# A change to a kernel

A Trainium2 kernel in raw Bass. Each change is traced through the code before it is run; then its result is given, and at the end why.

## The inputs

The reference program's inputs, by name, type and shape:

~~~text
x: float32 [3125, 256]
src: int32 [50000]
dst: int32 [50000]
L0_gnn_weight: float32 [256, 256]
L0_gnn_attn_l: float32 [4, 64]
L0_gnn_attn_r: float32 [4, 64]
L0_ffn_attention_mask: float32 [8, 1, 1, 128]
L0_ffn_wr: float32 [256, 1]
L0_ffn_br: float32 [1]
L0_ffn_w1: float32 [256, 1024]
L0_ffn_b1: float32 [1024]
L0_ffn_w2: float32 [1024, 256]
L0_ffn_b2: float32 [256]
L1_gnn_W: float32 [256, 256]
L1_gnn_b: float32 [256]
L1_ffn_W_fx: float32 [256, 512]
L1_ffn_b_fx: float32 [512]
L1_ffn_W_x: float32 [256, 512]
L1_ffn_b_x: float32 [512]
L1_ffn_W_slice: float32 [64, 64]
L1_ffn_b_slice: float32 [64]
L1_ffn_W_q: float32 [64, 64]
L1_ffn_W_k: float32 [64, 64]
L1_ffn_W_v: float32 [64, 64]
L1_ffn_W_out: float32 [512, 256]
L1_ffn_b_out: float32 [256]
L1_ffn_temperature: float32 [1, 8, 1, 1]
L2_gnn_W: float32 [256, 256]
L2_gnn_b: float32 [256]
L2_ffn_router_w: float32 [8, 256]
L2_ffn_w1: float32 [8, 256, 256]
L2_ffn_b1: float32 [8, 256]
L2_ffn_w2: float32 [8, 256, 256]
L2_ffn_b2: float32 [8, 256]
L3_gnn_W: float32 [256, 8, 32]
L3_gnn_att_src: float32 [8, 32]
L3_gnn_att_dst: float32 [8, 32]
L3_gnn_bias: float32 [256]
L3_ffn_Wr: float32 [256, 8]
L3_ffn_br: float32 [8]
L3_ffn_W1: float32 [8, 256, 512]
L3_ffn_b1: float32 [8, 512]
L3_ffn_W2: float32 [8, 512, 256]
L3_ffn_b2: float32 [8, 256]
L3_ffn_gamma: float32 [256]
L3_ffn_beta: float32 [256]
~~~

## The kernel

This version passes the check below. Parts that the changes do not touch are left out, as marked.

~~~python
import concourse.bass as bass
from concourse import mybir
from contextlib import ExitStack
F32 = mybir.dt.float32
I32 = mybir.dt.int32
BF16 = mybir.dt.bfloat16
ALU = mybir.AluOpType
ACT = mybir.ActivationFunctionType
AX = mybir.AxisListType
ds = bass.ds
P = 128
D = 256
# ... lines 13 to 15 left out
NT = (N_NODES + P - 1) // P
REST = N_NODES - (NT - 1) * P
CH = 5
NC = NT // CH
# ... lines 20 to 31 stand in the diff
S_GROUPS = SLOTS // GRP
LN_EPS = 1e-5
KSEL = 1561
CAP3 = float(-(-N_NODES * 5 // 4 // 8))
ORDER = ("g0", "f0", "g1", "t1", "g2", "m2", "g3", "f3", "n3")
GNNS = ("g0", "g1", "g2", "g3")
BIG_NUM = 3.0e38
AHEAD = 5
def tiles_before(st):
    return NT * ORDER.index(st)
def groups_at(q):
    return (T_GROUPS - q + TG - 1) // TG
def rows_before(st):
    return NT * GNNS.index(st)
class Chain:
    def __init__(self, sem):
        self.sem, self.done, self.turn = sem, 0, 0
    def mark(self, ins):
        ins.then_inc(self.sem, 1)
        self.done += 1
    def sync(self, eng):
        eng.wait_ge(self.sem, self.turn + self.done)
    def step(self, eng, ins):
        self.mark(ins)
        self.sync(eng)
# ... lines 57 to 61 left out
def build(nc, a, out):
    ctx = ExitStack()
    with ctx:
# ... lines 65 to 67 left out
        def sem(name):
            if name not in sems:
                sems[name] = ctx.enter_context(nc.semaphore(name))
            return sems[name]
        X = sb("X", [P, NT * D])
        ACC = sb("ACC", [P, NT * ROW])
        BIG = sb("BIG", [P, 12800])
# ... lines 75 to 79 left out
        SW = sb("SW", [P, CH * 512])
        OH = sb("OH", [P, 2 * GRP * P])
# ... lines 82 to 102 left out
        DINV = sb("DINV", [P, NT])
        DEG = sb("DEG", [P, NT])
        SMALL = sb("SMALL", [P, 6 * 200])
        IDN = sb("IDN", [P, 2 * NT], I32)
        SLI = sb("SLI", [P, 4], I32)
        SLF = sb("SLF", [P, 16])
        TMP = sb("TMP", [P, 2 * ROW])
        COEF = sb("COEF", [P, NT])
        CSTB = sb("CSTB", [P, 13 * D])
# ... lines 112 to 120 stand in the diff
        RANKROW = BIG[:, 5120:5120 + NT * P]
        JUNK = BIG[:, 5120 + NT * P:5120 + 2 * NT * P]
        HT = BIG[:, 0:8 * CW]
        dst2 = SW[:, 0:ET].bitcast(I32)
        dlo = SW[:, ET:2 * ET].bitcast(I32)
        dhi = SW[:, 2 * ET:3 * ET].bitcast(I32)
        dlob = SW[:, 3 * ET:3 * ET + ET // 2].bitcast(BF16)
        dhib = SW[:, 4 * ET:4 * ET + ET // 2].bitcast(BF16)
# ... lines 129 to 131 left out
        ob = OH[:, 0:HB * P].bitcast(BF16)
        oa = TMP[:, 0:HB * NT].bitcast(BF16)
        slot_src = SW[:, 0:512].bitcast(I32)
        slot_dst = SW[:, 512:1024].bitcast(I32)
        slot_srcf = SW[:, 1024:1536]
        slot_dstf = SW[:, 1536:2048]
        ADS = SMALL[:, 0:200]
        def tile(buf, t, w=D, stride=D):
            return buf[:, ds(t * stride, w)]
# ... lines 141 to 166 left out
        line = Chain(sem("dve_line"))
# ... lines 168 to 171 left out
        def turns(eng, body):
            with eng.Fori(0, TURNS - 1) as i:
# ... lines 174 to 181 left out
        def _(sp):
# ... lines 183 to 187 left out
            with nc.allow_non_contiguous_dma(reason="edge index columns"):
# ... lines 189 to 196 left out
            def store_table(st):
                for c in range(NC):
                    sp.wait_ge(sem("rows"), rows_before(st) + AHEAD + (c + 1) * CH)
                    sp.dma_start(table[c * CW:(c + 1) * CW, :].rearrange("(t p) c -> p t c", p=P),
# ... lines 201 to 206 stand in the diff
                sp.dma_start(B1[:, 0:8], a["L0_ffn_b1"].rearrange("(b p) -> p b", p=P)).then_inc(sem("ld_f0"), 16)
            sp.dma_start(CSTB[:, 2 * D:3 * D], a["L0_ffn_b2"].partition_broadcast(P)).then_inc(sem("ld_f0"), 16)
            sp.dma_start(CSTB[:, 3 * D:4 * D], a["L0_ffn_wr"].rearrange("a b -> (a b)").partition_broadcast(P)).then_inc(sem("ld_f0"), 16)
            sp.dma_start(SLF[:, 15:16], a["L0_ffn_br"].partition_broadcast(P)).then_inc(sem("ld_f0"), 16)
# ... lines 211 to 213 left out
            sp.dma_start(RANKROW, wtab.rearrange("a b -> (a b)").partition_broadcast(P)).then_inc(sem("f0_rankrow"), 16)
            for n, name in ((4, "L1_gnn_b"), (5, "L2_gnn_b"), (6, "L3_gnn_bias"), (7, "L3_ffn_gamma"), (8, "L3_ffn_beta")):
# ... lines 216 to 222 stand in the diff
            for n, name in enumerate(("W_slice", "W_q", "W_k", "W_v")):
                sp.dma_start(WB[0:64, 64 * n:64 * n + 64], a["L1_ffn_" + name]).then_inc(sem("ld_t1"), 16)
# ... lines 225 to 230 left out
            sp.dma_start(BSL, a["L1_ffn_b_slice"].partition_broadcast(P)).then_inc(sem("ld_t1"), 16)
            sp.wait_ge(sem("t1_mout"), 1)
# ... lines 233 to 239 stand in the diff
            with nc.allow_non_contiguous_dma(reason="bias columns"):
                sp.dma_start(B1[:, :].rearrange("p (e b) -> p e b", e=8), a["L2_ffn_b1"].rearrange("e (b p) -> p e b", p=P)).then_inc(sem("ld_m2"), 16)
# ... lines 242 to 247 left out
            sp.wait_ge(sem("a2_mm"), BODY + SLOTS)
            sp.dma_start(CSTB[:, 0:D], a["L3_gnn_att_src"].rearrange("h d -> (h d)").partition_broadcast(P)).then_inc(sem("ld_wg"), 16)
            sp.dma_start(CSTB[:, D:2 * D], a["L3_gnn_att_dst"].rearrange("h d -> (h d)").partition_broadcast(P)).then_inc(sem("ld_wg"), 16)
            store_table("g3")
# ... lines 252 to 254 left out
            e = [sp.value_load(CHOSEN[0:1, k:k + 1], min_val=0, max_val=7) for k in range(2)]
            one = lambda name, k: a[name][ds(e[k], 1)]
# ... lines 257 to 265 left out
            for c in range(NC):
                sp.wait_ge(sem("finished"), c + 1)
                full = min(CH, NT - 1 - c * CH)
                sp.dma_start(out[c * CW:c * CW + full * P, :].rearrange("(t p) c -> p t c", p=P),
# ... lines 270 to 273 left out
        def _(g):
# ... lines 275 to 286 left out
            g.indirect_dma_start(out=BIG[:, 0:D], out_offset=None, in_=a["x"],
                                 in_offset=bass.IndirectOffsetOnAxis(ap=IDX[:, :], axis=0)).then_inc(sem("first_gather"), 16)
            g.wait_ge(sem("first_gather"), 16)
            g.wait_ge(sem("table_stored"), 16 * NC)
            g.wait_ge(sem("ld_idn"), 32)
            for t in range(NT):
                g.indirect_dma_start(out=BIG[:, t * ROW:(t + 1) * ROW], out_offset=None, in_=table,
                                     in_offset=bass.IndirectOffsetOnAxis(ap=IDN[:, t:t + 1], axis=0)).then_inc(sem("g0_gathered"), 16)
                g.indirect_dma_start(out=ACC[:, t * ROW:(t + 1) * ROW], out_offset=None, in_=table,
                                     in_offset=bass.IndirectOffsetOnAxis(ap=IDN[:, NT + t:NT + t + 1], axis=0)).then_inc(sem("g0_gathered"), 16)
            g.wait_ge(sem("slot_tile"), 1)
            for k in range(4):
                g.indirect_dma_start(out=slot_src[:, k * P:(k + 1) * P], out_offset=None, in_=a["src"].rearrange("(t e) -> t e", e=P),
                                     in_offset=bass.IndirectOffsetOnAxis(ap=SLI[:, k:k + 1], axis=0)).then_inc(sem("ld_slots"), 16)
                g.indirect_dma_start(out=slot_dst[:, k * P:(k + 1) * P], out_offset=None, in_=a["dst"].rearrange("(t e) -> t e", e=P),
                                     in_offset=bass.IndirectOffsetOnAxis(ap=SLI[:, k:k + 1], axis=0)).then_inc(sem("ld_slots"), 16)
            def gather_slots(tb, st):
                g.wait_ge(sem("table_stored"), (GNNS.index(tb) + 1) * NC * 16)
                for n in range(SLOTS):
                    q = n // GRP % NG
                    if n % GRP == 0:
                        g.wait_ge(sem(f"{st}_mm"), BODY + n - 2 * GRP)
                    k = n % BODY
                    g.indirect_dma_start(out=G[:, k * ROW:(k + 1) * ROW], out_offset=None, in_=table,
                                         in_offset=bass.IndirectOffsetOnAxis(ap=SRCI[:, n:n + 1], axis=0)).then_inc(sem(f"{st}_in{q}"), 16)
            def gather_tiles(tb, st):
                g.wait_ge(sem("table_stored"), (GNNS.index(tb) + 1) * NC * 16)
# ... lines 314 to 323 stand in the diff
            g.wait_ge(sem("t1_fold"), 1)
            with g.Fori(0, NC) as c:
                for j in range(CH):
# ... lines 327 to 329 left out
                    g.tensor_tensor(WSUM, WSUM, SW[:, j * 512:(j + 1) * 512], ALU.add).then_inc(sem("t1_wsum"), 1)
            gather_tiles("g2", "a2")
            gather_slots("g3", "a3")
            with g.Fori(0, NC) as c:
                g.wait_ge(sem("a3_out"), c + 1)
                acc = ACC[:, ds(c * CH * ROW, CH * ROW)].rearrange("p (t c) -> p t c", c=ROW)[:, :, 0:D]
                g.tensor_tensor(acc, acc, CSTB[:, 6 * D:7 * D].unsqueeze(1).to_broadcast([P, CH, D]), ALU.add).then_inc(sem("a3_biased"), 1)
        @block.tensor
        def _(pe):
            pe.sem_inc(sem("tp"), AHEAD)
            pe.wait_ge(sem("cst"), 6)
            def turn(st, c, j):
# ... lines 342 to 344 left out
                for b in range(KB):
                    mm = pe.transpose(PB[j % 2][:, b * P:(b + 1) * P], XS[:, j * D + b * P:j * D + (b + 1) * P], IDENT[:, :])
# ... lines 347 to 352 stand in the diff
                        if at:
                            turn(st, *at)
# ... lines 355 to 360 stand in the diff
                        mm.then_inc(sem(f"{st}_mm"), 1)
                turn(st, 0, 0)
                turn(st, 0, 1)
                chunks(pe, body)
            hist = PB[7][:, 0:NT]
            def count(first, turns):
                with pe.Fori(0, turns) as i:
# ... lines 368 to 374 left out
            pe.sem_inc(sem("h_used"), 2)
# ... lines 376 to 378 left out
            project("g0", ROW)
# ... lines 380 to 384 left out
            for k in range(4):
                pe.transpose(PB[4][:, k * P:(k + 1) * P], slot_srcf[:, k * P:(k + 1) * P], IDENT[:, :])
                pe.transpose(PB[5][:, k * P:(k + 1) * P], slot_dstf[:, k * P:(k + 1) * P], IDENT[:, :])
                mm = pe.matmul(PB[6][0:1, k * P:(k + 1) * P], SLF[:, 4 + k:5 + k], IDENT[:, :], start=True, stop=True)
                pe.matmul(PB[3][0:1, k * P:(k + 1) * P], SLF[:, 8 + k:9 + k], IDENT[:, :], start=True, stop=True)
# ... lines 390 to 393 left out
            def ffn(st, w1, w2, ready1, ready2):
                pe.sem_inc(sem(f"{st}_hid"), AHEAD)
                def body(c, more):
                    pe.wait_ge(sem("xt"), tiles_before(st) + AHEAD + c * CH + CH)
                    pe.wait_ge(*ready1)
                    for h in range(8):
                        n = c * 8 + h
                        pe.wait_ge(sem(f"{st}_act"), AHEAD + n + 1 - 2)
                        for s in range(2):
                            for b in range(KB):
                                mm = pe.matmul(PB[2 + 2 * (h % 2) + s][:, 0:HALF], w1[:, b * 1024 + h * P:b * 1024 + (h + 1) * P],
                                               XT[:, b * CW + s * HALF:b * CW + (s + 1) * HALF], start=(b == 0), stop=(b == KB - 1))
                        mm.then_inc(sem(f"{st}_hid"), 1)
                    if more:
                        for j in range(CH):
                            turn(st, c + 1, j)
                    pe.wait_ge(sem(f"{st}_act"), AHEAD + c * 8 + 8)
                    pe.wait_ge(*ready2)
                    for j in range(CH):
                        n = c * CH + j
                        pe.wait_ge(sem(f"{st}_out"), AHEAD + n + 1 - (1 if j == 0 else 2))
                        for h in range(8):
                            mm = pe.matmul(PB[6 + j % 2][:, 0:D], HT[:, h * CW + j * P:h * CW + (j + 1) * P], w2[:, h * D:(h + 1) * D],
                                           start=(h == 0), stop=(h == 7))
                        mm.then_inc(sem(f"{st}_y"), 1)
# ... lines 419 to 426 left out
            def sum_slots(st, width):
                pe.sem_inc(sem(f"{st}_mm"), BODY)
                regs = [pe.alloc_register(f"{st}_tile{k}") for k in range(GRP)]
                def body(i, groups, tiles):
                    for q in range(groups):
                        n0 = (i * TG + q) * GRP
                        if q < tiles:
                            pe.wait_ge(sem(f"tiles_in{q}"), 16 * GRP * (i + 1 + (st == "a2") * groups_at(q)))
# ... lines 435 to 447 stand in the diff
            project("g1", D)
            sum_slots("a1", D)
            def slices(st):
                pe.wait_ge(sem("ld_t1"), 16 * 12)
                pe.wait_ge(sem("a1_acc"), BODY + SLOTS)
# ... lines 453 to 459 left out
                pe.sem_inc(sem(f"{st}_lg"), AHEAD)
                pe.sem_inc(sem(f"{st}_tok"), AHEAD)
# ... lines 462 to 464 left out
                def logits(c, j):
# ... lines 466 to 468 left out
                    for b in range(KB):
                        mm = pe.matmul(PB[2 + j % 2][:, :], XT[:, b * CW + j * P:b * CW + (j + 1) * P], WXS[:, b * 512:(b + 1) * 512],
                                       start=(b == 0), stop=(b == KB - 1))
                    mm.then_inc(sem(f"{st}_lg"), 1)
                def tokens(c, j):
                    n = c * CH + j
                    w = SW[:, j * 512:(j + 1) * 512]
# ... lines 476 to 482 left out
                def body(c, more):
                    for j in range(CH):
                        for k, part in ((2, lambda cc, jj: turn(st, cc, jj)), (1, logits)):
                            at = ahead(c, j, k, more)
                            if at:
                                part(*at)
                        tokens(c, j)
# ... lines 490 to 538 left out
            def experts(st):
                pe.sem_inc(sem(f"{st}_hid"), AHEAD)
# ... lines 541 to 586 left out
            def sum_attended(st):
                regs = [pe.alloc_register(f"{st}_win{k}") for k in range(GRP)]
# ... lines 589 to 606 left out
                pe.sem_inc(sem(f"{st}_mm"), BODY)
# ... lines 608 to 611 left out
                def body(i, end):
                    for q in range(NG):
                        g = i * NG + q
                        if q + 1 < end:
                            terms(g + 1, q + 1, (g + 1) * GRP)
                        pe.wait_ge(sem(f"{st}_scaled"), g + 1)
                        for k in range(GRP):
                            if k == 4 and q + 2 < end:
                                turned(g + 2, (q + 2) % NG, False)
                            n = i * BODY + q * GRP + k
                            pe.wait_ge(sem(f"{st}_acc"), BODY + n + 1 - 4)
                            pe.matmul(PB[k % 4][:, 0:ROW], OH4[:, (q * GRP + k) * P:(q * GRP + k + 1) * P],
                                      G[:, (q * GRP + k) * ROW:(q * GRP + k + 1) * ROW], start=True, stop=True).then_inc(sem(f"{st}_mm"), 1)
# ... lines 625 to 640 left out
            for b in range(KB):
                mm = pe.matmul(PB[3 + b][:, 0:P], OH[0:1, D + b * P:D + (b + 1) * P], ONES[0:1, :], start=True, stop=True)
# ... lines 643 to 645 left out
            for b in range(KB):
                mm = pe.matmul(PB[2][:, 0:8], OH[:, b * P:(b + 1) * P], WR[:, b * 8:b * 8 + 8], start=(b == 0), stop=(b == KB - 1))
# ... lines 648 to 650 left out
        def _(act):
            act.sem_inc(sem("xt"), AHEAD)
            def ln_root(st):
                act.wait_ge(sem("var"), ORDER.index(st) + 1)
                act.activation(T1[:, :], VAR[:, :], ACT.Sqrt).then_inc(sem("std"), 1)
            def to_xt(st, c, j):
                act.wait_ge(sem("tp"), tiles_before(st) + AHEAD + c * CH + j + 1)
                act.activation(XT[:, :].rearrange("p (b n) -> p b n", b=KB)[:, :, j * P:(j + 1) * P],
                               PB[j % 2][:, 0:D].rearrange("p (b n) -> p b n", b=KB), ACT.Copy).then_inc(sem("xt"), 1)
            def project(st):
                with act.Fori(0, NC) as c:
# ... lines 662 to 667 stand in the diff
                    act.activation(BIG[:, ds(t * D, D)], ACC[:, ds(t * ROW, D)], ACT.Relu, scale=DINV[:, ds(t, 1)]).then_inc(sem(f"{st}_relu"), 1)
            def ffn(st, func, root=None):
                act.sem_inc(sem(f"{st}_act"), AHEAD)
                def body(c, more, first=False):
                    for h in range(8):
                        act.wait_ge(sem(f"{st}_hid"), AHEAD + c * 8 + h + 1)
                        k = 2 + 2 * (h % 2)
                        for s in range(2):
                            ins = act.activation(HT[:, h * CW + s * HALF:h * CW + (s + 1) * HALF], PB[k + s][:, 0:HALF], func, bias=B1[:, h:h + 1])
                        ins.then_inc(sem(f"{st}_act"), 1)
                        if h == 1 and root and not first:
                            root(c - 1)
                    if more:
                        for j in range(CH):
                            to_xt(st, c + 1, j)
                for j in range(CH):
                    to_xt(st, 0, j)
                if root:
                    body(0, True, True)
                    with act.Fori(0, NC - 2) as i:
# ... lines 688 to 692 left out
            project("g0")
            act.wait_ge(sem("deg"), 1)
            act.activation(DINV[:, :], VAR[:, :], ACT.Sqrt).then_inc(sem("dinv"), 1)
            act.wait_ge(sem("g0_logit"), 1)
            act.activation(ADS[:, 0:4 * NT], ADS[:, 0:4 * NT], ACT.Exp).then_inc(sem("g0_exp"), 1)
            ln_root("f0")
            act.wait_ge(sem("f0_scoreP"), 1)
# ... lines 700 to 706 stand in the diff
                    act.wait_ge(sem(f"{st}_lg"), AHEAD + c * CH + j + 1 - CH)
                    to_xt(st, c, j)
                def exps(c, j):
                    w = SW[:, j * 512:(j + 1) * 512]
                    act.wait_ge(sem(f"{st}_sub"), c * CH + j + 1)
                    act.activation(w, w, ACT.Exp).then_inc(sem(f"{st}_exp"), 1)
                def body(c, more):
                    for j in range(CH):
                        for k, part in ((2, turned), (1, exps)):
                            at = ahead(c, j, k, more)
                            if at:
                                part(*at)
                        to_swt(st, c * CH + j)
# ... lines 720 to 724 left out
                act.activation(ATT, ATT, ACT.Exp, scale=0.125).then_inc(sem(f"{st}_exp2"), 1)
            def to_swt(st, n):
                act.wait_ge(sem(f"{st}_tok"), AHEAD + n + 1)
                act.activation(SWT.rearrange("p (b n) -> p b n", b=4)[:, :, ds(n * P, P)], PB[7][:, :].rearrange("p (b n) -> p b n", b=4),
                               ACT.Copy).then_inc(sem(f"{st}_swt"), 1)
            relus("a1")
# ... lines 731 to 737 stand in the diff
            act.sem_inc(sem(f"{st}_act"), AHEAD)
            def body(c, more):
                act.wait_ge(sem(f"{st}_sub"), c + 1)
                act.activation(COMB, COMB, ACT.Exp).then_inc(sem(f"{st}_exp"), 1)
                for h in range(16):
                    act.wait_ge(sem(f"{st}_hid"), AHEAD + c * 16 + h + 1)
                    for s in range(2):
                        ins = act.activation(HT[:, (h % 4) * CW + s * HALF:(h % 4) * CW + (s + 1) * HALF], PB[2 + 2 * (h % 2) + s][:, 0:HALF],
                                             ACT.Gelu, bias=B1[:, h:h + 1])
                    ins.then_inc(sem(f"{st}_act"), 1)
                if more:
                    for j in range(CH):
                        to_xt(st, c + 1, j)
            for j in range(CH):
                to_xt(st, 0, j)
            chunks(act, body)
            ln_root("g3")
            project("g3")
            st = "a3"
            act.sem_inc(sem(f"{st}_z"), 1)
            def copy_turned(g, r):
                for s in range(2):
                    act.wait_ge(sem(f"{st}_turned"), 2 * g + s + 1)
                    act.activation(OHT[:, (r * 2 + s) * 512:(r * 2 + s + 1) * 512], PB[4 + s][:, :], ACT.Copy).then_inc(sem(f"{st}_tpc"), 1)
# ... lines 762 to 768 left out
            def body(i, end):
                for q in range(NG):
                    g = i * NG + q
                    if q + 2 < end:
                        copy_turned(g + 2, q % 2)
                    if q + 1 < end:
                        exps(g + 1, (q + 1) % NG)
# ... lines 776 to 783 left out
            def root(c):
                act.wait_ge(sem("var"), ORDER.index("n3") + c + 1)
# ... lines 786 to 789 left out
        def _(v):
            v.sem_inc(sem("rows"), AHEAD)
# ... lines 792 to 825 left out
            def moments(st):
                v.wait_ge(sem("bn"), tiles_before(st) + NT)
                s6 = ST6[:, :].rearrange("p (t k) -> p k t", k=6)
                line.mark(v.tensor_tensor(T1[:, :], s6[:, 1, :], s6[:, 4, :], ALU.subtract))
                line.mark(v.tensor_tensor(MEAN[:, :], s6[:, 1, :], s6[:, 4, :], ALU.add))
                line.step(v, v.tensor_tensor(T2[:, :], s6[:, 2, :], s6[:, 5, :], ALU.add))
                line.step(v, v.tensor_tensor(T1[:, :], T1[:, :], T1[:, :], ALU.mult))
                line.mark(v.tensor_scalar(MEAN[:, :], MEAN[:, :], 0.5, None, ALU.mult))
                line.mark(v.tensor_scalar(T1[:, :], T1[:, :], 0.25, LN_EPS, ALU.mult, ALU.add))
                line.sync(v)
                v.scalar_tensor_tensor(VAR[:, :], T2[:, :], 1.0 / D, T1[:, :], ALU.mult, ALU.add).then_inc(sem("var"), 1)
                v.wait_ge(sem("std"), ORDER.index(st) + 1)
# ... lines 838 to 841 left out
            def ln_apply(st, c, j, keep):
                t = c * CH + j
                v.wait_ge(sem("tp"), tiles_before(st) + AHEAD + t + 1 - CH)
                v.tensor_scalar(XS[:, j * D:(j + 1) * D], tile(X, t), MEAN[:, ds(t, 1)], RSTD[:, ds(t, 1)],
                                ALU.subtract, ALU.mult).then_inc(sem("xs"), 1)
                if keep:
                    line.mark(v.tensor_scalar(tile(X, t), tile(X, t), ONEP[:, ds(t, 1)], NMR[:, ds(t, 1)], ALU.mult, ALU.add))
            def attention_columns(dst, left, right, w, done):
# ... lines 850 to 853 left out
                v.sem_inc(sem(done), 1)
            v.wait_ge(sem("ld_x"), 32)
            v.wait_ge(sem("x_padded"), 1)
            ln_stats("g0")
# ... lines 858 to 863 stand in the diff
                        at = ahead(c, j, 3, more)
                        if at:
                            ln_apply(st, *at, False)
                        t = c * CH + j
                        v.wait_ge(sem(f"{st}_mm"), AHEAD + t + 1)
                        if scaled:
                            ins = v.tensor_scalar(tile(ACC, t, width, ROW), PB[2 + j][:, 0:width], DINV[:, ds(t, 1)], None, ALU.mult)
                        else:
                            ins = v.tensor_copy(tile(ACC, t, min(width, ROW), ROW), PB[2 + j][:, 0:min(width, ROW)])
                            if width > ROW:
                                ins = v.tensor_copy(AD[:, ds(t * 8, 8)], PB[2 + j][:, ROW:width])
                        ins.then_inc(sem("rows"), 1)
                for j in range(3):
                    ln_apply(st, 0, j, False)
                chunks(v, body)
            project("g0", ROW, False)
# ... lines 880 to 894 left out
            line.step(v, v.tensor_tensor(le, rank, IOTAP[:, :].unsqueeze(2).to_broadcast([P, 4, NT - 1]), ALU.is_le))
            line.step(v, v.tensor_reduce(SLF[:, 0:4], le, AX.X, ALU.add))
# ... lines 897 to 908 stand in the diff
            line.mark(v.tensor_copy(slot_srcf, slot_src))
            line.step(v, v.tensor_copy(slot_dstf, slot_dst))
            for k in range(4):
                ins = v.tensor_scalar(slot_dstf[:, k * P:(k + 1) * P], slot_dstf[:, k * P:(k + 1) * P], SLF[:, k:k + 1], None, ALU.subtract)
# ... lines 913 to 928 left out
            line.step(v, v.tensor_tensor(al, heads(ACC[:, :])[:, :, D:D + 4], heads(BIG[:, 0:NT * ROW])[:, :, D + 4:D + 8], ALU.add))
# ... lines 930 to 932 left out
            v.tensor_tensor(al, al, T1[:, :].unsqueeze(2).to_broadcast([P, NT, 4]), ALU.subtract).then_inc(sem("g0_logit"), 1)
# ... lines 934 to 969 left out
            def coefficients(c):
                for t in range(c * CH, (c + 1) * CH):
                    score = NODE_SCORE[:, t:t + 1]
                    line.mark(v.tensor_scalar(JUNK[:, t * P:NT * P], RANKROW[:, t * P:NT * P], score, 0.0, ALU.is_gt, ALU.add, accum_out=SC[:, t:t + 1]))
                    if t:
                        line.mark(v.tensor_scalar(JUNK[:, 0:t * P], RANKROW[:, 0:t * P], score, 0.0, ALU.is_ge, ALU.add, accum_out=SC[:, NT + t:NT + t + 1]))
                    line.step(v, v.scalar_tensor_tensor(OH[:, 0:P], RANKROW[:, t * P:(t + 1) * P], score, LOWER[:, :], ALU.is_equal, ALU.mult,
# ... lines 977 to 980 left out
                line.step(v, v.tensor_scalar(T1[:, cs], T1[:, cs], float(KSEL), None, ALU.is_lt))
                line.step(v, v.tensor_tensor(COEF[:, cs], T1[:, cs], NODE_SCORE[:, cs], ALU.mult))
            v.sem_inc(sem("f0_out"), AHEAD)
            for j in range(CH):
                ln_apply("f0", 0, j, True)
            for c in range(NC):
                if c + 1 < NC:
                    for j in range(CH):
                        ln_apply("f0", c + 1, j, True)
# ... lines 990 to 997 left out
                    line.step(v, v.scalar_tensor_tensor(tile(X, t), TMP[:, (j % 2) * D:(j % 2 + 1) * D], COEF[:, t:t + 1], tile(X, t), ALU.mult, ALU.add))
                chunk_stats(c)
# ... lines 1000 to 1006 stand in the diff
                regs = [v.alloc_register(f"{st}_row{k}") for k in range(GRP)]
                def body(i, groups):
                    for q in range(groups):
                        n0 = (i * TG + q) * GRP
                        v.wait_ge(sem(f"{st}_mm"), BODY + n0)
                        onehot((q + 1) % 2, n0 + GRP)
                        v.load(regs, WROW[0:1, ds(n0, GRP)])
                        for k in range(GRP):
                            row = v.snap(regs[k], min_val=0, max_val=(NT - 1) * ROW)
                            v.wait_ge(sem(f"{st}_mm"), BODY + n0 + k + 1)
                            v.wait_ge(sem(f"{st}_acc"), BODY + n0 + k)
                            dst = ACC[:, ds(row, width)]
                            v.tensor_tensor(dst, dst, PB[k][:, 0:width], ALU.add).then_inc(sem(f"{st}_acc"), 1)
                with v.Fori(0, S_GROUPS // TG) as i:
                    body(i, TG)
                body(S_GROUPS // TG, S_GROUPS % TG)
                v.wait_ge(sem(f"{st}_acc"), BODY + SLOTS)
                for r in regs:
                    v.free_register(r)
# ... lines 1026 to 1032 stand in the diff
                line.step(v, v.tensor_tensor(T1[:, :], DEG[:, :], DINV[:, :], ALU.mult))
                with v.Fori(0, NC) as c:
                    line.enter(c, CH)
                    for j in range(CH):
                        t = c * CH + j
                        line.mark(v.scalar_tensor_tensor(tile(ACC, t, D, ROW), bias, T1[:, ds(t, 1)], tile(ACC, t, D, ROW), ALU.mult, ALU.add))
# ... lines 1039 to 1041 left out
                with v.Fori(0, NC) as c:
                    line.enter(c, 1)
                    v.wait_ge(sem(f"{sums}_relu"), (c + 1) * CH)
                    line.step(v, v.tensor_tensor(chunk(X, c), chunk(X, c), chunk(BIG, c), ALU.add))
                    chunk_stats(c)
                line.leave(NC, 1)
            gcn("g1", "a1", CSTB[:, 4 * D:5 * D])
# ... lines 1049 to 1051 left out
            line.mark(v.tensor_copy(BXR.rearrange("p (h n) -> p h n", h=8), BX.unsqueeze(2).to_broadcast([64, 8, P])))
            line.mark(v.memset(TMP[:, 0:512], 0.0))
            line.mark(v.memset(WSUM, 0.0))
# ... lines 1055 to 1060 left out
            line.mark(v.tensor_tensor(g8(WXS[:, 0:512]), g8(PB[0][:, :]), rt, ALU.mult))
# ... lines 1062 to 1065 left out
            v.sem_inc(sem(f"{st}_lgc"), AHEAD)
# ... lines 1067 to 1069 left out
            def shift(c, j):
# ... lines 1071 to 1077 left out
                v.tensor_tensor(g8(w), g8(w), SMALL[:, j * 8:j * 8 + 8].unsqueeze(2).to_broadcast([P, 8, 64]), ALU.subtract).then_inc(sem(f"{st}_sub"), 1)
            def normalise(c, j):
# ... lines 1080 to 1085 left out
                v.tensor_scalar(sm, sm, MASK[:, ds(n, 1)], None, ALU.mult).then_inc(sem(f"{st}_rs"), 1)
                v.wait_ge(sem(f"{st}_rs"), n + 1)
                v.tensor_tensor(g8(w), g8(w), sm.unsqueeze(2).to_broadcast([P, 8, 64]), ALU.mult).then_inc(sem(f"{st}_sw"), 1)
            def body(c, more):
                for j in range(CH):
                    at = ahead(c, j, 3, more)
                    if at:
                        apply(*at)
                    normalise(c, j)
                    at = ahead(c, j, 1, more)
                    if at:
                        shift(*at)
# ... lines 1098 to 1123 left out
            v.tensor_tensor(g8(ATT), g8(PB[5][0:64, :]), smb, ALU.subtract).then_inc(sem(f"{st}_sub2"), 1)
# ... lines 1125 to 1162 left out
            v.memset(ACC[:, 0:CH * D], 0.0).then_inc(sem(f"{st}_b2zero"), 1)
            moments(st)
            v.wait_ge(sem("ld_m2"), 16 * 9)
            v.sem_inc(sem(f"{st}_out"), AHEAD)
            v.sem_inc(sem(f"{st}_b2"), AHEAD)
# ... lines 1168 to 1175 left out
            def body(c, more):
                v.wait_ge(sem(f"{st}_logits"), c + 1)
                line.step(v, v.tensor_reduce(BEST, r8(PB[1][:, 0:8 * CH]), AX.X, ALU.max))
                v.tensor_tensor(r8(COMB), r8(PB[1][:, 0:8 * CH]), wide(BEST), ALU.subtract).then_inc(sem(f"{st}_sub"), 1)
# ... lines 1180 to 1208 left out
                for k in range(3):
                    w = min(512, CH * D - k * 512)
                    xx = X[:, ds(c * CH * D + k * 512, w)]
                    ins = v.tensor_tensor(xx, xx, PB[3 + k][:, 0:w], ALU.add)
# ... lines 1213 to 1226 left out
            v.wait_ge(sem("rows"), rows_before(st) + AHEAD + NT)
# ... lines 1228 to 1230 left out
            v.sem_inc(sem(f"{st}_umax"), 1)
# ... lines 1232 to 1241 left out
            v.wait_ge(sem("table_stored"), (GNNS.index(st) + 1) * NC * 16)
            line.step(v, v.memset(ACC[:, :], 0.0))
            st = "a3"
            v.sem_inc(sem(f"{st}_acc"), BODY)
            r8 = lambda buf: buf.rearrange("p (k h) -> p k h", h=8)
            def onehot(r, first):
                v.tensor_tensor(OH4[:, r * GRP * P:(r + 1) * GRP * P].rearrange("p (k n) -> p k n", k=GRP),
                                IOTA[:, :].unsqueeze(1).to_broadcast([P, GRP, P]),
                                DREL[:, ds(first, GRP)].unsqueeze(2).to_broadcast([P, GRP, P]), ALU.is_equal).then_inc(sem(f"{st}_oh"), 1)
            def logits(g, r, gathered):
                v.wait_ge(sem(f"{st}_in{r}"), gathered)
                v.wait_ge(sem(f"{st}_ad"), g + 1)
                rows = G[:, r * GRP * ROW:(r + 1) * GRP * ROW].rearrange("p (k c) -> p k c", c=ROW)
                terms = PB[6 + r % 2][:, 0:16 * GRP].rearrange("p (k c) -> p k c", c=16)
                z, low = r8(TMP[:, (r % 2) * 64:(r % 2 + 1) * 64]), r8(TMP[:, 128:192])
# ... lines 1257 to 1259 left out
                v.tensor_tensor(z, z, terms[:, :, 8:16], ALU.subtract).then_inc(sem(f"{st}_z"), 1)
            def scale(g, r, first, count):
                if first == 0:
                    v.wait_ge(sem(f"{st}_exp"), g + 1)
                for k in range(first, first + count):
                    row = G[:, (r * GRP + k) * ROW:(r * GRP + k + 1) * ROW]
                    chans = row[:, 0:D].rearrange("p (h d) -> p h d", h=8)
                    ins = v.tensor_tensor(chans, chans, row[:, D:D + 8].unsqueeze(2).to_broadcast([P, 8, 32]), ALU.mult)
# ... lines 1268 to 1273 left out
            regs = [v.alloc_register(f"{st}_row{k}") for k in range(GRP)]
            per = 3
            def body(i, end):
                for q in range(NG):
                    g = i * NG + q
                    n0 = i * BODY + q * GRP
                    v.wait_ge(sem(f"{st}_mm"), BODY + n0)
                    if q + 3 < end:
                        onehot((q + 3) % NG, n0 + 3 * GRP)
                    v.load(regs, WROW[0:1, ds(n0, GRP)])
                    for k in range(GRP):
                        if q + 1 == end:
                            pass
                        elif k == 2:
                            logits(g + 1, (q + 1) % NG, 16 * GRP * (i + 1 + (q + 1) // NG))
                        elif k > 3:
                            scale(g + 1, (q + 1) % NG, (k - 4) * 2, 2)
                        row = v.snap(regs[k], min_val=0, max_val=(NT - 1) * ROW)
                        v.wait_ge(sem(f"{st}_mm"), BODY + n0 + k + 1)
                        v.wait_ge(sem(f"{st}_acc"), BODY + n0 + k)
                        dst = ACC[:, ds(row, ROW)]
                        v.tensor_tensor(dst, dst, PB[k % 4][:, 0:ROW], ALU.add).then_inc(sem(f"{st}_acc"), 1)
# ... lines 1296 to 1300 left out
            v.wait_ge(sem(f"{st}_acc"), BODY + SLOTS)
# ... lines 1302 to 1310 left out
            def body(c, more):
                if more:
                    scaled_sums(c + 1)
                v.wait_ge(sem("a3_biased"), c + 1)
                line.step(v, v.scalar_tensor_tensor(chunk(X, c), chunk(ACC, c, D, ROW), 0.0, chunk(X, c), ALU.max, ALU.add))
                chunk_stats(c)
# ... lines 1317 to 1327 left out
            v.tensor_scalar(OH[0:1, D:2 * D], PB[0][0:1, 0:D], 1.0 / N_NODES, None, ALU.mult).then_inc(sem(f"{st}_mean_sb"), 1)
# ... lines 1329 to 1335 left out
            def softmax8(n):
                line.step(v, v.tensor_reduce(S1, R, AX.X, ALU.max))
                v.tensor_scalar(R, R, S1, None, ALU.subtract).then_inc(sem(f"{st}_sub"), 1)
# ... lines 1339 to 1357 left out
            v.tensor_scalar(SMALL[:, 48:49], B2_, B1_, None, ALU.subtract).then_inc(sem(f"{st}_sub"), 1)
# ... lines 1359 to 1371 left out
            v.sem_inc(sem(f"{st}_out"), AHEAD)
# ... lines 1373 to 1384 left out
            def finish(c):
                v.wait_ge(sem("std"), ORDER.index("n3") + c + 1)
# ... lines 1387 to 1396 left out
            def body(c, first, more):
                v.wait_ge(sem("xs"), tiles_before(st) + c * CH + CH)
                for j in range(CH):
                    line.mark(v.tensor_tensor(tile(ACC, c * CH + j, D, ROW), XS[:, j * D:(j + 1) * D], CSTB[:, 0:D], ALU.add))
                line.sync(v)
                if more:
                    for j in range(CH):
                        ln_apply(st, c + 1, j, False)
                if not first:
                    finish(c - 1)
                for j in range(CH):
                    t = c * CH + j
                    o = tile(ACC, t, D, ROW)
                    v.wait_ge(sem(f"{st}_y"), t + 1)
                    v.tensor_tensor(o, PB[6 + j % 2][:, 0:D], o, ALU.add).then_inc(sem(f"{st}_out"), 1)
                    v.wait_ge(sem(f"{st}_out"), AHEAD + t + 1)
                    v.bn_stats(tile(ST6, t, 6, 6), o).then_inc(sem("bn"), 1)
                out_moments(c)
# ... lines 1415 to 1443 left out
~~~

## The check

Each version is built for the chip and then run in the instruction-level simulator with its race detector on. The run must end, and the outputs must be finite and agree with the reference within bounds. A version can fail by a data race, a semaphore race, a deadlock, NaN or inf, wrong values, a read of memory that it has not written, or a refusal by the build. The simulator fills memory that was never written with NaN and refuses most reads of bytes that still belong to an earlier tile.

## Change 1, to the kernel above

~~~diff
--- before.py
+++ after.py
@@ -20,12 +20,13 @@
 CW = CH * P
 HALF = CW // 2
 ROW = 264
+W3 = 3 * D
 ET = 392
 SLOTS = 416
 GRP = 8
 NG = 4
 BODY = GRP * NG
-TG = 6
+TG = 4
 RING = TG * GRP
 TURNS = SLOTS // BODY
 T_GROUPS = ET // GRP
@@ -112,9 +113,13 @@
         B1 = sb("B1", [P, 16])
         PB = [ctx.enter_context(nc.psum_tensor(f"PB{i}", [P, 512], F32)) for i in range(8)]
         table = nc.dram_tensor("table", (NT * P, ROW), F32, kind="Internal").ap()
+        parts = nc.dram_tensor("parts", (NT * P, W3), BF16, kind="Internal").ap()
         wtab = nc.dram_tensor("wtab", (1, NT * P), F32, kind="Internal").ap()
         G = BIG[:, 0:BODY * ROW]
-        GT = BIG[:, 0:RING * ROW]
+        GT = BIG[:, 0:RING * W3 // 2].bitcast(BF16)
+        SPLIT = BIG[:, 0:NT * W3 // 2].bitcast(BF16)
+        REST1 = SW[:, 0:2 * D]
+        OHB = OH[:, 0:GRP * P].bitcast(BF16)
         TSRC = CSTB[:, 0:ET + GRP].bitcast(I32)
         tile_src = SW[:, 2048:2560].bitcast(I32)
         tile_srcf = SW[:, 0:512]
@@ -201,6 +206,12 @@
                                  ACC[:, c * CH * ROW:(c + 1) * CH * ROW].rearrange("p (t c) -> p t c", c=ROW)).then_inc(sem("table_stored"), 16)
                     sp.wait_ge(sem("table_stored"), (GNNS.index(st) * NC + c + 1) * 16)
             store_table("g0")
+            def store_parts(st):
+                for c in range(NC):
+                    sp.wait_ge(sem(f"{st}_lo"), (c + 1) * CH)
+                    sp.dma_start(parts[c * CW:(c + 1) * CW, :].rearrange("(t p) c -> p t c", p=P),
+                                 SPLIT[:, c * CH * W3:(c + 1) * CH * W3].rearrange("p (t c) -> p t c", c=W3)).then_inc(sem("table_stored"), 16)
+                    sp.wait_ge(sem("table_stored"), (GNNS.index(st) * NC + c + 1) * 16)
             sp.dma_start(WA[:, 0:KB * 1024].rearrange("p (b c) -> p b c", b=KB), a["L0_ffn_w1"].rearrange("(b p) c -> p b c", p=P)).then_inc(sem("ld_f0"), 16)
             sp.dma_start(WB[:, 0:8 * D].rearrange("p (b c) -> p b c", b=8), a["L0_ffn_w2"].rearrange("(b p) c -> p b c", p=P)).then_inc(sem("ld_f0"), 16)
             with nc.allow_non_contiguous_dma(reason="bias columns"):
@@ -216,7 +227,7 @@
                 sp.dma_start(CSTB[:, n * D:(n + 1) * D], a[name].partition_broadcast(P)).then_inc(sem("ld_bias"), 16)
             sp.wait_ge(sem("g0_mm"), AHEAD + NT)
             sp.dma_start(wg[:, :, 0:D], a["L1_gnn_W"].rearrange("(b p) c -> p b c", p=P)).then_inc(sem("ld_wg"), 16)
-            store_table("g1")
+            store_parts("g1")
             sp.wait_ge(sem("f0_y"), NT)
             sp.dma_start(WA[:, 1024:2048].rearrange("p (b c) -> p b c", b=KB), a["L1_ffn_W_fx"].rearrange("(b p) c -> p b c", p=P)).then_inc(sem("ld_t1"), 16)
             sp.dma_start(WA[0:64, 2048:4096].rearrange("p (h c) -> p h c", h=8), a["L1_ffn_W_xT"].rearrange("(h p) c -> p h c", p=64)).then_inc(sem("ld_t1"), 16)
@@ -233,7 +244,7 @@
             sp.dma_start(MM[64:P, :], MO).then_inc(sem("t1_moved"), 16)
             sp.wait_ge(sem("g1_mm"), AHEAD + NT)
             sp.dma_start(wg[:, :, 0:D], a["L2_gnn_W"].rearrange("(b p) c -> p b c", p=P)).then_inc(sem("ld_wg"), 16)
-            store_table("g2")
+            store_parts("g2")
             sp.wait_ge(sem("t1_out"), NT)
             sp.dma_start(WA[:, :].rearrange("p (e b c) -> p e b c", e=8, b=KB), a["L2_ffn_w1"].rearrange("e (b p) c -> p e b c", p=P)).then_inc(sem("ld_m2"), 16)
             sp.dma_start(WB[:, :].rearrange("p (e b c) -> p e b c", e=8, b=KB), a["L2_ffn_w2"].rearrange("e (b p) c -> p e b c", p=P)).then_inc(sem("ld_m2"), 16)
@@ -314,10 +325,10 @@
                 g.wait_ge(sem("slots_ready"), 1)
                 for n in range(ET):
                     q = n // GRP % TG
-                    if n % GRP == 0:
-                        g.wait_ge(sem(f"{st}_mm"), BODY + n - 2 * GRP)
+                    if n % 4 == 0:
+                        g.wait_ge(sem(f"{st}_mm"), BODY + n - 4)
                     k = n % RING
-                    g.indirect_dma_start(out=GT[:, k * ROW:(k + 1) * ROW], out_offset=None, in_=table,
+                    g.indirect_dma_start(out=GT[:, k * W3:(k + 1) * W3], out_offset=None, in_=parts,
                                          in_offset=bass.IndirectOffsetOnAxis(ap=TSRC[:, n:n + 1], axis=0)).then_inc(sem(f"tiles_in{q}"), 16)
             gather_tiles("g1", "a1")
             g.sem_inc(sem("t1_wsum"), AHEAD)
@@ -347,6 +358,8 @@
                 mm.then_inc(sem("tp"), 1)
             def project(st, width):
                 pe.sem_inc(sem(f"{st}_mm"), AHEAD)
+                if st in ("g1", "g2"):
+                    pe.sem_inc(sem(f"{st}_hi"), AHEAD)
                 def body(c, more):
                     for j in range(CH):
                         at = ahead(c, j, 2, more)
@@ -355,6 +368,8 @@
                         n = c * CH + j
                         pe.wait_ge(sem("xt"), tiles_before(st) + AHEAD + n + 1)
                         pe.wait_ge(sem("rows"), rows_before(st) + AHEAD + n + 1 - CH)
+                        if st in ("g1", "g2"):
+                            pe.wait_ge(sem(f"{st}_hi"), AHEAD + n + 1 - CH)
                         for b in range(KB):
                             mm = pe.matmul(PB[2 + j][:, 0:width], XT[:, b * CW + j * P:b * CW + (j + 1) * P],
                                            WG[:, b * GW:b * GW + width], start=(b == 0), stop=(b == KB - 1))
@@ -435,13 +450,17 @@
                         pe.wait_ge(sem(f"{st}_oh"), i * TG + q + 1)
                         pe.load(regs, TROW[0:1, ds(n0, GRP)])
                         for k in range(GRP):
-                            t = pe.snap(regs[k], min_val=0, max_val=(RING - 1) * ROW)
+                            t = pe.snap(regs[k], min_val=0, max_val=(RING - 1) * W3)
                             pe.wait_ge(sem(f"{st}_acc"), BODY + n0 + k + 1 - GRP)
-                            pe.matmul(PB[k][:, 0:width], OH[:, ((q % 2) * GRP + k) * P:((q % 2) * GRP + k + 1) * P],
-                                      GT[:, ds(t, width)], start=True, stop=True).then_inc(sem(f"{st}_mm"), 1)
-                with pe.Fori(0, S_GROUPS // TG) as i:
+                            for part in range(3):
+                                mm = pe.matmul(PB[k][:, 0:width], OHB[:, ((q % 2) * GRP + k) * P:((q % 2) * GRP + k + 1) * P],
+                                               GT[:, ds(t + part * D, width)], start=(part == 0), stop=(part == 2))
+                            mm.then_inc(sem(f"{st}_mm"), 1)
+                with pe.Fori(0, T_GROUPS // TG) as i:
                     body(i, TG, TG)
-                body(S_GROUPS // TG, S_GROUPS % TG, T_GROUPS % TG)
+                body(T_GROUPS // TG, TG, T_GROUPS % TG)
+                if S_GROUPS % TG:
+                    body(S_GROUPS // TG, S_GROUPS % TG, T_GROUPS % TG)
                 for r in regs:
                     pe.free_register(r)
             pe.wait_ge(sem("ld_wg"), 16)
@@ -662,6 +681,19 @@
                     for j in range(CH):
                         act.wait_ge(sem(f"{st}_mm"), AHEAD + c * CH + j + 1 - CH)
                         to_xt(st, c, j)
+            def project_parts(st):
+                for n in range(NT):
+                    act.wait_ge(sem(f"{st}_mm"), AHEAD + n + 1 - CH)
+                    to_xt(st, n // CH, n % CH)
+                    if n:
+                        parts_of(st, n - 1)
+                parts_of(st, NT - 1)
+            def parts_of(st, n):
+                act.wait_ge(sem(f"{st}_mm"), AHEAD + n + 1)
+                act.wait_ge(sem("dinv"), 1)
+                act.activation(SPLIT[:, n * W3:n * W3 + D], PB[2 + n % CH][:, 0:D], ACT.Copy, scale=DINV[:, n:n + 1]).then_inc(sem(f"{st}_hi"), 1)
+                act.wait_ge(sem(f"{st}_rest"), n + 1)
+                act.activation(SPLIT[:, n * W3 + D:n * W3 + 2 * D], REST1[:, (n % 2) * D:(n % 2 + 1) * D], ACT.Copy).then_inc(sem(f"{st}_mid"), 1)
             def relus(st):
                 act.wait_ge(sem(f"{st}_acc"), BODY + SLOTS)
                 with act.Fori(0, NT) as t:
@@ -700,7 +732,7 @@
             act.activation(TMP[0:NT, 0:P], PB[2][0:NT, 0:P], ACT.Copy).then_inc(sem("f0_scoreT"), 1)
             ffn("f0", ACT.Gelu_apprx_tanh)
             ln_root("g1")
-            project("g1")
+            project_parts("g1")
             def slices(st):
                 act.sem_inc(sem(f"{st}_swt"), AHEAD)
                 def turned(c, j):
@@ -731,7 +763,7 @@
             ln_root("t1")
             slices("t1")
             ln_root("g2")
-            project("g2")
+            project_parts("g2")
             relus("a2")
             st = "m2"
             ln_root(st)
@@ -858,6 +890,30 @@
             v.wait_ge(sem("ld_w0"), 16 * 3)
             v.wait_ge(sem("h_used"), 2 + 2 * H_EARLY)
             attention_columns(lambda b, k: WG[:, b * GW + D + 4 * k:b * GW + D + 4 * k + 4], CSTB[:, 0:D], CSTB[:, D:2 * D], 4, "g0_weights")
+            def project_parts(st):
+                def row(t):
+                    v.wait_ge(sem(f"{st}_mm"), AHEAD + t + 1)
+                    v.tensor_scalar(tile(ACC, t, D, ROW), PB[2 + t % CH][:, 0:D], DINV[:, t:t + 1], None, ALU.mult).then_inc(sem("rows"), 1)
+                def rest(t):
+                    v.wait_ge(sem("rows"), rows_before(st) + AHEAD + t + 1)
+                    v.wait_ge(sem(f"{st}_hi"), AHEAD + t + 1)
+                    v.tensor_tensor(REST1[:, (t % 2) * D:(t % 2 + 1) * D], tile(ACC, t, D, ROW), SPLIT[:, t * W3:t * W3 + D], ALU.subtract).then_inc(sem(f"{st}_rest"), 1)
+                def low(t):
+                    v.wait_ge(sem(f"{st}_rest"), t + 1)
+                    v.wait_ge(sem(f"{st}_mid"), t + 1)
+                    v.tensor_tensor(SPLIT[:, t * W3 + 2 * D:t * W3 + 3 * D], REST1[:, (t % 2) * D:(t % 2 + 1) * D], SPLIT[:, t * W3 + D:t * W3 + 2 * D],
+                                    ALU.subtract).then_inc(sem(f"{st}_lo"), 1)
+                for t in range(3):
+                    ln_apply(st, 0, t, False)
+                for t in range(NT + 2):
+                    if t + 3 < NT:
+                        ln_apply(st, (t + 3) // CH, (t + 3) % CH, False)
+                    if t < NT:
+                        row(t)
+                    if 0 <= t - 2:
+                        low(t - 2)
+                    if 0 <= t - 1 < NT:
+                        rest(t - 1)
             def project(st, width, scaled):
                 def body(c, more):
                     for j in range(CH):
@@ -897,12 +953,12 @@
             line.step(v, v.tensor_tensor(SLF[:, 8:12], IOTAP[:, :], SLF[:, 0:4], ALU.subtract))
             line.step(v, v.tensor_scalar(SLF[:, 8:12], SLF[:, 8:12], float(ET - 1), None, ALU.min))
             v.tensor_copy(SLI[:, :], SLF[:, 8:12]).then_inc(sem("slot_tile"), 1)
-            line.step(v, v.tensor_scalar(SMALL[:, 0:4], SLF[:, 8:12], 1366.0, None, ALU.mult))
+            line.step(v, v.tensor_scalar(SMALL[:, 0:4], SLF[:, 8:12], 2048.0, None, ALU.mult))
             line.step(v, v.tensor_copy(SMALL[:, 4:8].bitcast(I32), SMALL[:, 0:4]))
             line.step(v, v.tensor_scalar(SMALL[:, 8:12].bitcast(I32), SMALL[:, 4:8].bitcast(I32), 16, None, ALU.arith_shift_right))
             line.step(v, v.tensor_copy(SMALL[:, 0:4], SMALL[:, 8:12].bitcast(I32)))
             line.step(v, v.scalar_tensor_tensor(SLF[:, 8:12], SMALL[:, 0:4], -float(RING), SLF[:, 8:12], ALU.mult, ALU.add))
-            line.mark(v.tensor_scalar(SLF[:, 8:12], SLF[:, 8:12], float(ROW), None, ALU.mult))
+            line.mark(v.tensor_scalar(SLF[:, 8:12], SLF[:, 8:12], float(W3), None, ALU.mult))
             line.mark(v.tensor_scalar(SLF[:, 4:8], SLF[:, 0:4], float(ROW), None, ALU.mult))
             line.step(v, v.tensor_scalar(SLF[:, 0:4], SLF[:, 0:4], float(P), None, ALU.mult))
             v.wait_ge(sem("ld_slots"), 8 * 16)
@@ -1000,7 +1056,7 @@
             def sum_slots(st, width):
                 v.sem_inc(sem(f"{st}_acc"), BODY)
                 def onehot(half, first):
-                    v.tensor_tensor(OH[:, half * GRP * P:(half + 1) * GRP * P].rearrange("p (k n) -> p k n", k=GRP),
+                    v.tensor_tensor(OHB[:, half * GRP * P:(half + 1) * GRP * P].rearrange("p (k n) -> p k n", k=GRP),
                                     IOTA[:, :].unsqueeze(1).to_broadcast([P, GRP, P]),
                                     DREL[:, ds(first, GRP)].unsqueeze(2).to_broadcast([P, GRP, P]), ALU.is_equal).then_inc(sem(f"{st}_oh"), 1)
                 onehot(0, 0)
@@ -1026,7 +1082,7 @@
             def gcn(st, sums, bias):
                 moments(st)
                 v.wait_ge(sem("dinv"), 1)
-                project(st, D, True)
+                project_parts(st)
                 v.wait_ge(sem("table_stored"), (GNNS.index(st) + 1) * NC * 16)
                 v.wait_ge(sem("rows"), rows_before(st) + AHEAD + NT)
                 v.wait_ge(sem("ld_bias"), 16 * 5)
~~~

### Trace

1. Hunks in order.
 - Constants: W3 = 768, TG 6→4, so RING = 32.
 - New names: DRAM `parts`; bf16 views SPLIT (BIG), OHB (OH); fp32 REST1 = SW[:, 0:512]. GT becomes a bf16 view.
 - SP: `store_parts` waits `{st}_lo` and replaces `store_table` for g1 and g2.
 - GpSimd: gather every 4 tiles with wait `BODY + n - 4`, source `parts`.
 - PE project: extra wait on `{st}_hi`. PE sum_slots: three bf16 matmuls per slot, loops split by T_GROUPS.
 - ACT: `project_parts`/`parts_of`, semaphores `_hi`, `_mid`, waiting on `_rest`.
 - DVE: `project_parts` with row/rest/low; slot arithmetic uses 2048 and W3; one-hots go to OHB.

2. Sizes. ET/GRP gives T_GROUPS = 49; SLOTS/GRP gives S_GROUPS = 52. N_NODES is in an omitted line; JUNK must end inside BIG's 12800, so 5120 + 256·NT ≤ 12800 and NT ≤ 30; as a multiple of 5, the SLOTS − ET excess of 24 = NT − 1 suggests NT = 25. SPLIT then takes 25·384 = 9600 floats and GT 32·384 = 12288, both within BIG. OHB is 2048 bf16, two halves of 1024. They fit.

3. Ring reuse. Is tile n overwritten too early? A slot lags its tile by at most 24. Tiles n..n+3 overwrite tiles up to n-29, whose last slot is n-5. The wait `BODY + n - 4` means slots 0..n-5 are finished. Exact. In the other direction, PE at slot group n0 needs tile n0+7, whose gather waits at n0+4 for slots below n0, already done. No cycle there.

4. Counts. `groups_at` with TG 4 gives 13, 12, 12, 12, which sum to 49. PE runs i = 0..11 with four tile groups, then i = 12 with four slot groups and one tile group; 52 % 4 = 0 skips the rest. DVE runs 13 trips of 4 and then zero groups. The 52 groups agree, and an even TG keeps the one-hot half alternating. The largest offset read from GT is 31·768 + 512 + 256 = 24576, its exact width. The divide is 2048/65536 = 1/32, and 391·2048 = 800768 is exact in fp32.

5. Operands. The sum matmul has bf16 on both sides, fp32 PSUM output of 1 KiB per bank, `start=(part == 0)`. DVE reads at most one PSUM operand in `row`, none in `rest` or `low`. The ACT copy takes a [P, 1] scale, which the Trainium skill's ScalarE page gives as an ACTIVATE operand. The split hi + mid + low keeps about 24 bits, so values should hold.

6. REST1 has two slots. rest(t-1) overwrites rest(t-3); `low(t-3)` had waited `_mid` ≥ t-2 in the previous trip, so ACT's read is over, and low's own read is covered by the wait of `low(t-2)` for `_rest` ≥ t-1, since rest(t-2) comes after low(t-3) on DVE. That access is covered.

7. New PSUM readers of PB[2+j]: ACT hi and DVE row both read the same bank. Can these overlap? For tile 0, row(0) waits `_mm` ≥ AHEAD+1, and ACT's hi(0) waits the same value with nothing between the two. The Trainium skill's PSUM page says that a ScalarE read and a VectorE read of one bank × quadrant collide on the chip. Whether the simulator flags a read against a read is not shown. PE's refill is guarded by both `rows` and `_hi`. Suspicion left standing, then the interlock must be traced.

8. Dependencies for g1, tile by tile.
 - ACT order: to_xt(0); to_xt(1), parts_of(0); to_xt(2), parts_of(1); to_xt(3), parts_of(2); to_xt(4), parts_of(3).
 - parts_of(n) blocks on `act.wait_ge(sem(f"{st}_rest"), n + 1)`.
 - DVE order at trip t: ln_apply(t+3), row(t), low(t-2), rest(t-1).
 - PE order: turn(0), turn(1); then for tile n, turn(n+2), waits, matmul(n).
 
 So rest(n) comes after row(n+1), which needs matmul(n+1).

9. First trips. matmul(0) needs xt(0), and to_xt(0) is free. turn(3) precedes matmul(1); it reuses PB[1], last read by to_xt(1), which ACT runs before parts_of(0). matmul(1) runs; row(1) and rest(0) follow; parts_of(0) finishes. Then to_xt(2) runs, turn(4) reuses PB[0] after to_xt(2), matmul(2) runs, then row(2), low(0), rest(1). parts_of(1) finishes and ACT performs to_xt(3). These trips move.

10. Trip with n = 3. PE's `at = ahead(c, j, 2, more)` at j = 3 gives tile 5, which is j = 0 of chunk 1, and `turn(st, *at)` comes before matmul(3). The transpose target is `PB[j % 2]`: tile 4 has j = 4, hence PB[0]; tile 5 has j = 0, hence PB[0] too. Alternation breaks at a chunk edge, so turn(5) must follow to_xt(4), the reader of tile 4 in PB[0]. The wait inside `turn` is among the omitted lines. The printed lines offer no other ordering: before turn(5), PE has waited xt only through tile 2. The working kernel needs this order on its unchanged path, and the twin case in ffn writes it out as `- (1 if j == 0 else 2)`.

11. With that order, the cycle is followed:
 - PE turn(5) waits for to_xt(4).
 - ACT reaches to_xt(4) only after parts_of(2), which waits `g1_rest` ≥ 3.
 - rest(2) is in DVE trip 3, behind row(3).
 - row(3) waits `g1_mm` ≥ AHEAD + 4, that is matmul(3).
 - matmul(3) stands behind turn(5) on PE's in-order queue.
 
 Can any credit break it? `_mm` is seeded with AHEAD and the wait includes AHEAD; `_rest` has no seed and needs exactly three increments; only rest(0) and rest(1) have run. Four engine positions close the circle. The old ACT loop had only `_mm` at distance CH before to_xt, so to_xt(4) did not need matmul(3) and the circle did not exist.

12. If turn(5) did not wait for to_xt(4), PE would write PB[0] while ACT may still read it, a race instead. That would equally have struck the unchanged kernel, so the waiting form is the consistent one.

13. Remaining places. `store_parts` waits `_lo` per chunk, low being last; GT overwrites SPLIT only after `table_stored` reaches all chunks. SPLIT's first write follows `g1_mm`, behind f0's matmuls on PE, so HT is no longer read. These hold.

14. Weighing. The cycle at tile 3 of the first g1 projection occurs on every schedule and before any gather of `parts`. The shared-bank read of step 7 is possible, earlier in time but not known to be reported. The forecast is a deadlock; what uncertainty remains lies in the omitted wait in `turn`.

Verdict before the run: it deadlocks (chance of passing: 10 in 100).

### Result

The version failed with a data race.

~~~text
PsumBankConflict: PSUM bank conflict (core 0): Activation READ(PB2) and the earlier DVE READ(PB2) both use PSUM bank 2, partitions 0-31, and nothing orders them: the earlier instruction is DVE instruction #576 and engine Activation is only synchronized with DVE instructions through #574.
Prior Instruction I-12994 : DVE TensorScalarPtr wait:S[g1_mm]>=6 out=[dt.float32@ACC_set:[[6600, 128], [1, 256]]] in=[dt.float32@PB2_set:[[512, 128], [1, 256]], dt.float32@DINV_set:[[25, 128], [1, 1]]] op0=AluOpType.mult reverse0=False op1=AluOpType.bypass reverse1=False apply_transpose=False is_tensor_scalar_addr=False is_scalar_tensor_tensor=False is_tensor_tensor_scan=False negate_second_output=False  update:S[rows]++1
Current Instruction I-10821 : ACT Activation wait:S[dinv]>=1 out=[dt.bfloat16@BIG_set:[[25600, 128], [1, 256]]] in=[dt.float32@PB2_set:[[512, 128], [1, 256]], 0, dt.float32@DINV_set:[[25, 128], [1, 1]], 0] func=ActivationFunctionType.Copy  update:S[g1_hi]++1
~~~

## Trying a fix

Step 7 found it: DVE #576, `row(0)` at `g1_mm` >= 6, and ACT's hi read share PB2; ACT is synchronized only through #574. `parts_of` must wait for `rows`. Step 11's likely circle, in the same function, also needs `to_xt` one tile further ahead.

~~~diff
--- before.py
+++ after.py
@@ -686,9 +686,11 @@
                     act.wait_ge(sem(f"{st}_mm"), AHEAD + n + 1 - CH)
                     to_xt(st, n // CH, n % CH)
-                    if n:
-                        parts_of(st, n - 1)
+                    if n > 1:
+                        parts_of(st, n - 2)
+                parts_of(st, NT - 2)
                 parts_of(st, NT - 1)
             def parts_of(st, n):
                 act.wait_ge(sem(f"{st}_mm"), AHEAD + n + 1)
+                act.wait_ge(sem("rows"), rows_before(st) + AHEAD + n + 1)
                 act.wait_ge(sem("dinv"), 1)
                 act.activation(SPLIT[:, n * W3:n * W3 + D], PB[2 + n % CH][:, 0:D], ACT.Copy, scale=DINV[:, n:n + 1]).then_inc(sem(f"{st}_hi"), 1)
~~~

`rows` orders each hi read after its DVE read for g1 and g2, and PE's refill still waits for both. After `to_xt(n)`, `parts_of(n - 2)` needs only matmul(n - 1), whose preceding turn(n + 1) needs at most `to_xt(n)`; so the circle opens. DVE's `low(t - 2)` still finds its part, and the drain covers the last two tiles. Reuse of SW and BIG against left-out lines remains the main risk, but a pass is likelier. Chance of passing: 76 in 100.

The patched version passed the check.

The run confirms that the patch's two edits together pass; neither was run alone, and the patched version was not run on a chip. The `rows` wait cures the conflict and gives up the overlap of the two reads of one bank. It makes the kept `{st}_mm` wait redundant. The forecast's "needs at most `to_xt(n)`" guesses at the left-out wait in `turn`, and no run showed that the circle existed. The three-part split stays.

## Why change 1 failed

The Trainium skill's PSUM page counts a ScalarE read with a VectorE read of one bank × quadrant as a collision, and the check applies that rule. Before the change only DVE read the projection's results in these banks, so PE's `rows` wait was enough. A chip would be harmed whenever the two reads overlap: that page measured `PSUM_COLLISION` and mostly wrong data for colliding readers.

The trace in hindsight. Step 7 reached the cause and then let it go: "Whether the simulator flags a read against a read is not shown." The check lists a data race among its failures, and the page cited in that step counts a read against a read on one bank as a collision. Step 14 then called the conflict "possible"; the order is missing on every schedule and the conflict is met at tile 0, before step 11's tile 3. Ranking it first needed only those two facts.

Step 11's cycle depends on the omitted wait in `turn`, so it is likely, but no run showed it. The patched version does not have it. With `parts_of(st, n - 2)`, ACT reaches `to_xt(4)` after `parts_of(1)`, which needs rest(1) and hence matmul(2), ahead of turn(5) on PE. The message confirms step 2's NT = 25 through `DINV_set:[[25, 128]`.

To carry over. When a change gives one quadrant of a PSUM bank a second reading engine, look for an order between the two readers: waiting on the same matmul count, and holding the refill until both finish, leaves them unordered and is a bank conflict even for two reads.
